# A change to a kernel

A Trainium2 kernel in raw Bass for eight cores. Each change is traced through the code before it is run; then its result is given, and at the end why.

## The inputs

From the reference program:

~~~python
kernel_name = 'mk_adj_preln_d1_adj_r2_00ff48'
_drawn_inputs = setup_inputs
def setup_inputs(seed: int=0):
    np.random.seed(seed)
    _w = jnp.asarray
    def _rec_inputs():
        import jax
        import jax.numpy as jnp
        _gk = jax.random.key(seed)
        x = 7.22e-05 + 1 * jax.random.normal(jax.random.fold_in(_gk, 1), (4096, 512), jnp.float32)
        _w = (1.0 + jnp.arange(4096, dtype=jnp.float32)) ** (-0.5)
        _w = _w / _w.mean()
        _pij = jnp.clip(0.00390625 * _w[:, None] * _w[None, :], 0.0, 1.0)
        _a = jax.random.uniform(jax.random.fold_in(_gk, 2), (4096, 4096)) < _pij
        _af = _a.astype(jnp.float32)
        adj = _af
        return (x, adj)
    x, adj = _rec_inputs()
    def _L0_gnn_setup():
        import jax, jax.numpy as jnp
        import numpy as np
        N = 4096
        D = 512
        key = jax.random.key(seed)
        ks = jax.random.split(key, 13)
        w_scale = 1.0 / np.sqrt(D)
        inp = {'query': jax.random.normal(ks[0], (N, D), dtype=jnp.float32), 'key': jax.random.normal(ks[1], (N, D), dtype=jnp.float32), 'value': jax.random.normal(ks[2], (N, D), dtype=jnp.float32), 'adj_matrix': jax.random.randint(ks[3], (N, N), 0, 2).astype(jnp.float32), 'Wq': jax.random.normal(ks[4], (D, D), dtype=jnp.float32) * w_scale, 'bq': jax.random.normal(ks[5], (D,), dtype=jnp.float32) * 0.01, 'Wk': jax.random.normal(ks[6], (D, D), dtype=jnp.float32) * w_scale, 'bk': jax.random.normal(ks[7], (D,), dtype=jnp.float32) * 0.01, 'Wv': jax.random.normal(ks[8], (D, D), dtype=jnp.float32) * w_scale, 'bv': jax.random.normal(ks[9], (D,), dtype=jnp.float32) * 0.01, 'Wm': jax.random.normal(ks[10], (D, D), dtype=jnp.float32) * w_scale, 'bm': jax.random.normal(ks[11], (D,), dtype=jnp.float32) * 0.01}
        return inp
    _L0_gnn_all = _L0_gnn_setup()
    _L0_gnn_in = {k: v for k, v in _L0_gnn_all.items() if k in ('key', 'value', 'Wq', 'bq', 'Wk', 'bk', 'Wv', 'bv', 'Wm', 'bm')}
    del _L0_gnn_all
    return {'x': x, 'adj': adj, 'L0_gnn_key': _L0_gnn_in['key'], 'L0_gnn_value': _L0_gnn_in['value'], 'L0_gnn_Wq': _L0_gnn_in['Wq'], 'L0_gnn_bq': _L0_gnn_in['bq'], 'L0_gnn_Wk': _L0_gnn_in['Wk'], 'L0_gnn_bk': _L0_gnn_in['bk'], 'L0_gnn_Wv': _L0_gnn_in['Wv'], 'L0_gnn_bv': _L0_gnn_in['bv'], 'L0_gnn_Wm': _L0_gnn_in['Wm'], 'L0_gnn_bm': _L0_gnn_in['bm']}
def setup_inputs(seed=0):
    import zlib
    import numpy as np
    out = dict(_drawn_inputs(seed))
    spreads = {}
    factors = {'L0_gnn_bq': 59.222, 'L0_gnn_bk': 64.0, 'L0_gnn_bv': 6.173, 'L0_gnn_bm': 5.768}
    for name, (base, spread) in spreads.items():
        noise = np.random.default_rng([zlib.crc32(name.encode()), seed]).standard_normal(out[name].shape)
        drawn = base * np.exp(spread * noise) if base else spread * noise
        out[name] = jnp.asarray(drawn.astype(out[name].dtype))
    for name, factor in factors.items():
        out[name] = (out[name] * factor).astype(out[name].dtype)
    return out
~~~

## The kernel

This version passes the check below. Parts that the changes do not touch are left out, as marked.

~~~python
from contextlib import ExitStack
import concourse.bass as bass
from concourse import mybir
ALU = mybir.AluOpType
ACT = mybir.ActivationFunctionType
F32 = mybir.dt.float32
F32R = mybir.dt.float32r
U32 = mybir.dt.uint32
AX = mybir.AxisListType
P = 128
CORES = 8
N = 4096
D = 512
ROWS = N // CORES
T = ROWS // P
KC = D // P
CHUNK = 512
C = N // CHUNK
SUBS = CHUNK // P
PAIRS = N // P // 2
FIRST = 10
ITEM = KC * CHUNK
HALF = ITEM // 2
WM, WV, WQ, WK = range(4)
UNSPLIT = 3
OPENING = 768
RAW = 4
SLOTS = 6
PARTS = ((0, 0), (0, 1), (1, 0))
PIECES = 2 * PAIRS
WEIGHT_SPLITS = [(i, k) for k in range(UNSPLIT, KC) for i in (WM, WV)] + [(i, k) for i in (WQ, WK) for k in range(KC)]
ORDER = {piece: n + 1 for n, piece in enumerate(WEIGHT_SPLITS)}
EPS = 1e-5
NORM_BY_DVE, NORM_BY_ACT = (0, 2), (1, 3)
STORES = [(t, slice(0, D)) for t in range(T - 1)] + [(T - 1, slice(n * D // 2, (n + 1) * D // 2)) for n in range(2)]
SCORE_DIV = float(N) ** 0.5
THRESHOLD = 1e-5 * SCORE_DIV
PENALTY = 1e9 * SCORE_DIV
STEEP = float(2.0 ** 71)
HIGHEST = 3.0e38
def build(nc, x, opening, opening_rest, weights, stream, adj_chunks, vecs_in, bm, out):
    with ExitStack() as ctx:
        sb = lambda name, shape, dt=F32: ctx.enter_context(nc.sbuf_tensor(name, shape, dt))
        sem = lambda name: ctx.enter_context(nc.semaphore(name))
        scores = sb("scores", [P, 2 * PAIRS, ROWS])
        raw = sb("raw", [P, RAW, HALF])
        parts = sb("parts", [P, SLOTS, 2, HALF], F32R)
        rows = sb("rows", [P, 2, T, CHUNK])
        hq = sb("hq", [P, KC, 2, ROWS], F32R)
        turned = sb("turned", [P, KC, 2, ROWS], F32R)
        m_parts = sb("m_parts", [P, KC, 2, D], F32R)
        lowest = sb("lowest", [P, 2, ROWS])
        sums = sb("sums", [P, 2, ROWS])
        row_bc = sb("row_bc", [P, ROWS])
        out_bias = sb("out_bias", [P, D])
        ident = sb("ident", [P, P])
        ones = sb("ones", [P, P])
        ones_hi = sb("ones_hi", [P, P], F32R)
        vecs = sb("vecs", [P, 3, KC])
        steep_bias = sb("steep_bias", [P, 1])
        bn = sb("bn", [P, T, 6])
        mean_var = sb("mean_var", [P, T, 2])
        rstd = sb("rstd", [P, T])
        newton = sb("newton", [P, T])
        std = sb("std", [P, T])
        eps_bias = sb("eps_bias", [P, 1])
        bq_bk = sb("bq_bk", [P, 1])
        bq_bk_parts = sb("bq_bk_parts", [P, KC])
        row_low = sb("row_low", [P, T])
        row_sum = sb("row_sum", [P, T])
        duo = [ctx.enter_context(nc.psum_tensor(f"duo{i}", [P, 2, 512], F32)) for i in range(2)]
        solo = [ctx.enter_context(nc.psum_tensor(f"solo{i}", [P, 512], F32)) for i in range(4)]
        head_in = [[sem(f"head_in{i}_{k}") for k in range(KC)] for i in range(4)]
        opening_in = [sem(f"opening_in{n}") for n in range(3)]
        x_in = [sem(f"x_in{t}") for t in range(T)]
        raw_in = [sem(f"raw_in{s}") for s in range(RAW)]
        adj_in = [sem(f"adj_in{s}") for s in range(2)]
        vecs_here, bm_here, x_again, stored = sem("vecs_here"), sem("bm_here"), sem("x_again"), sem("stored")
        weight_hi, weight_lo, piece_hi, piece_lo = sem("weight_hi"), sem("weight_lo"), sem("piece_hi"), sem("piece_lo")
        ident_zero, ident_ready, ones_ready, eps_ready, root_there, pool_set = (
            sem(s) for s in ("ident_zero", "ident_ready", "ones_ready", "eps_ready", "root_there", "pool_set"))
# ... lines 82 to 87 left out
        qk_ready, qk_hi, qk_lo = sem("qk_ready"), sem("qk_hi"), sem("qk_lo")
        c_parts, c_row, c_here = sem("c_parts"), sem("c_row"), sem("c_here")
        seeded, pair_ready, scored, abs_done, steep, masked, low_done = (
            sem(s) for s in ("seeded", "pair_ready", "scored", "abs_done", "steep", "masked", "low_done"))
        ones_split, bias_parts, bias_hi, bias_lo, bias_ready, bias_added, x_biased = (
            sem(s) for s in ("ones_split", "bias_parts", "bias_hi", "bias_lo", "bias_ready", "bias_added", "x_biased"))
        low_joined, low_turned, low_spread, low_bc = (
            sem(s) for s in ("low_joined", "low_turned", "low_spread", "low_bc"))
        shifted, exped, p_hi, p_lo, p_used, summed = (
            sem(s) for s in ("shifted", "exped", "p_hi", "p_lo", "p_used", "summed"))
        low_kept, low_gap, fade_ready, first_done, faded, sums_faded = (
            sem(s) for s in ("low_kept", "low_gap", "fade_ready", "first_done", "faded", "sums_faded"))
        sum_joined, sum_turned, sums_ready = sem("sum_joined"), sem("sum_turned"), sem("sums_ready")
        att_ready, att_hi, att_lo = sem("att_ready"), sem("att_hi"), sem("att_lo")
        out_ready, rows_out = sem("out_ready"), sem("rows_out")
        def bank(n):
            return duo[n // 2][:, n % 2, :] if n < 4 else solo[n - 4][:, :]
        ATT = (5, 6, 7, 0)
        OUT = (1, 2, 3, 4, 6)
        SUM_BANK = ATT[0]
        def raw_weight(i, k):
            return scores[:, PAIRS + (2 * k + i if i in (WM, WV) else 4 * i + k), :]
        first_slices = scores[:, PAIRS:PAIRS + 2, :].rearrange("p a b -> p (a b)")
        first_wm = first_slices[:, 0:OPENING].rearrange("p (h c) -> p h c", h=2)[:, :, 0:D // 2]
        def first_wv(d):
            at = d * OPENING // 2 + D // 2 if d < 2 else OPENING + (d - 2) * P
            return first_slices[:, at:at + P]
        def weight_part(i, part, k):
            slot, at = (0, i) if i in (WM, WV) else ((1 if i == WQ else 3) + k // 2, k % 2)
            return parts[:, slot, part, at * CHUNK:(at + 1) * CHUNK]
        def piece_part(s, part):
            return parts[:, (s + 5) % SLOTS, part, :]
        def weight_ready(eng, i, k):
            eng.wait_ge(weight_hi, ORDER[i, k])
            eng.wait_ge(weight_lo, ORDER[i, k])
        def piece_ready(eng, s):
            eng.wait_ge(piece_hi, s + 1)
            eng.wait_ge(piece_lo, s + 1)
        def bias_split(part):
            return turned[:, 0, part, :]
        def pair_of(g):
            return scores[:, 2 * g:2 * g + 2, :]
        def slot_of(g, part):
            home = hq if g // 2 % 2 else turned
            return home[:, 2 * g % KC:2 * g % KC + 2, part, :]
        def p_part(j, part):
            home = hq if j // 4 % 2 else turned
            return home[:, j % KC, part, :]
        def steep_of(g):
            if g < PAIRS - 3:
                return pair_of(g + 2)
            half = (g - (PAIRS - 3)) % 2
            return rows[:, 0, 2 * half:2 * half + 2, :]
        def both(ap):
            return ap.unsqueeze(1).broadcast_to([P, 2, ROWS])
        with nc.Block() as block:
            @block.sync
            def _(sp):
                def load_weight(i, k):
                    sp.dma_start(raw_weight(i, k), weights[bass.ts(KC * i + k, P), :]).then_inc(head_in[i][k], 16)
                def load_x(t):
                    sp.dma_start(rows[:, 0, t, :], x[bass.ts(t, P), :]).then_inc(x_in[t], 16)
                def load_piece(s):
                    if s >= RAW:
                        piece_ready(sp, s - RAW)
                    sp.dma_start(raw[:, s % RAW, :], stream[bass.ts(s, P), :]).then_inc(raw_in[s % RAW], 16)
                def load_adj(c):
                    if c == 0:
                        sp.wait_ge(normed, len(NORM_BY_DVE))
                        sp.wait_ge(normed_too, len(NORM_BY_ACT))
                    elif c == 1:
                        sp.wait_ge(h_turned, KC)
                    else:
                        sp.wait_ge(scored, 2 * (c - 1))
                    sp.dma_start(rows[:, c % 2, :, :].rearrange("p t m -> p (t m)"),
                                 adj_chunks[bass.ts(c, P), :]).then_inc(adj_in[c % 2], 16)
                for n in range(2):
                    sp.dma_start(first_slices[:, n * OPENING // 2:(n + 1) * OPENING // 2],
                                 opening[bass.ts(n, P), :]).then_inc(opening_in[n], 16)
                sp.dma_start(first_slices[:, OPENING:2 * D], opening_rest).then_inc(opening_in[2], 16)
                load_x(0)
                load_weight(WM, 1)
                load_weight(WV, 1)
                for t in range(1, T):
                    load_x(t)
                for k in range(2, KC):
                    load_weight(WM, k)
                    load_weight(WV, k)
                for i in (WQ, WK):
                    for k in range(KC):
                        load_weight(i, k)
                sp.dma_start(vecs[:, :, :].rearrange("p v k -> p (v k)"), vecs_in).then_inc(vecs_here, 16)
                load_piece(0)
                load_piece(1)
                load_adj(0)
                sp.dma_start(out_bias[:, :], bm.partition_broadcast(P)).then_inc(bm_here, 16)
                load_piece(2)
                load_piece(3)
                load_adj(1)
                for s in range(RAW, PIECES):
                    load_piece(s)
                    if s % 2 == 0 and 2 <= s // 2 - 2 < C:
                        load_adj(s // 2 - 2)
                sp.wait_ge(masked, PAIRS)
                sp.dma_start(rows[:, 0, :, :], x.rearrange("(t p) d -> p t d", p=P)).then_inc(x_again, 16)
                for n, (t, cut) in enumerate(STORES):
                    sp.wait_ge(rows_out, n + 1)
                    sp.dma_start(out[bass.ts(t, P), cut], rows[:, 1, t, cut]).then_inc(stored, 16)
                sp.wait_ge(stored, 16 * len(STORES))
            @block.tensor
            def _(pe):
                def three(to, w, m, start, stop, seeds=False):
                    for n, (a, b) in enumerate(PARTS):
                        last = nc.tensor.matmul(to, w(a), m(b), start=start and n == 0, stop=stop and n == len(PARTS) - 1,
                                                skip_group_check=seeds)
                    return last
                def m_product(k):
                    for d in range(KC):
                        cut = slice(d * P, (d + 1) * P)
                        if k == 0:
                            if d != 1:
                                pe.wait_ge(opening_in[min(d, 2)], 16)
                            for h in range(2):
                                if d == 0 and h == 1:
# ... lines 212 to 240 left out
                for k in range(KC):
# ... lines 242 to 244 left out
                    for o in range(KC):
# ... lines 246 to 249 left out
                        if k == KC - 1:
                            last.then_inc(q_ready, 1)
                for k in range(KC):
                    weight_ready(pe, WK, k)
                    pe.wait_ge(q_hi, k + 1)
                    pe.wait_ge(q_lo, k + 1)
                    if k == KC - 2:
                        pe.wait_ge(c_parts, 1)
                        pe.wait_ge(ones_ready, 1)
                        nc.tensor.matmul(bank(3), ones[:, :], row_bc[:, :], start=True, stop=True).then_inc(c_row, 1)
                    for e in range(KC):
                        if k == 0:
                            pe.wait_ge(m_lo, e + 1)
                        last = three(bank(4 + e), lambda a: weight_part(WK, a, k)[:, e * P:(e + 1) * P],
                                     lambda b: turned[:, k, b, :], k == 0, k == KC - 1)
                        if k == KC - 1:
                            last.then_inc(qk_ready, 1)
                def score_block(g, half):
                    for k in range(KC):
                        if g == 0 and half == 0:
                            pe.wait_ge(qk_hi, k + 1)
                            pe.wait_ge(qk_lo, k + 1)
                        at = k * 2 * P + half * P
                        last = three(duo[g % 2][:, half, :], lambda a: piece_part(g, a)[:, at:at + P],
                                     lambda b: hq[:, k, b, :], False, k == KC - 1, seeds=True)
                    return last
                def turn_low(n, to, low):
                    pe.wait_ge(low_joined, n)
                    for t in range(T):
                        last = nc.tensor.transpose(bank(to)[:, t * P:(t + 1) * P], low[:, t * P:(t + 1) * P], ident[:, :])
                    last.then_inc(low_turned, 1)
                def spread_low(n, to, spread):
                    pe.wait_ge(low_spread, n)
                    for t in range(T):
                        last = nc.tensor.transpose(bank(to)[:, t * P:(t + 1) * P], spread[:, t * P:(t + 1) * P], ident[:, :])
                    last.then_inc(low_bc, 1)
                for g in range(PAIRS):
                    piece_ready(pe, g)
                    pe.wait_ge(seeded, g + 1)
                    score_block(g, 0)
                    if g == 3:
                        pe.wait_ge(ones_split, 1)
                        pe.wait_ge(bias_hi, 1)
                        pe.wait_ge(bias_lo, 1)
                        nc.tensor.matmul(bank(5), ones_hi[:, :], bias_split(0), start=True, stop=False)
                        nc.tensor.matmul(bank(5), ones_hi[:, :], bias_split(1), start=False, stop=True).then_inc(bias_ready, 1)
                    if g == FIRST + 2:
                        spread_low(1, 4, scores[:, 2 * PAIRS - 1, :])
                    score_block(g, 1).then_inc(pair_ready, 1)
                    if g == FIRST + 1:
                        turn_low(1, 6, scores[:, 2 * PAIRS - 2, :])
                def block_times_values(j, d, start, stop, seeds):
                    at = j % 2 * D + d * P
                    return three(bank(ATT[d]), lambda a: piece_part(PAIRS + j // 2, a)[:, at:at + P],
                                 lambda b: p_part(j, b), start, stop, seeds)
                pe.wait_ge(scored, PAIRS - 1)
                pe.wait_ge(bias_added, 1)
                for g in range(PAIRS):
# ... lines 308 to 310 left out
                    if g in (FIRST - 1, PAIRS - 1):
                        for d in range(KC):
                            for h in range(2):
                                last = block_times_values(2 * g + h, d, False, h == 1, g >= FIRST)
                            last.then_inc(first_done if g == FIRST - 1 else att_ready, 1)
                        continue
                    for h in range(2):
                        for d in range(KC):
                            if g == FIRST and h == 0:
                                pe.wait_ge(faded, d + 1)
                            last = block_times_values(2 * g + h, d, g == 0 and h == 0, False, g >= FIRST)
                        if g == 6 and h == 1:
                            pe.wait_ge(scored, PAIRS)
                            turn_low(2, 2, scores[:, 0, :])
                        if g == 7 and h == 0:
                            spread_low(2, 1, scores[:, 1, :])
                    last.then_inc(p_used, 1)
                pe.wait_ge(shifted, PAIRS)
                for n, (t, cut) in enumerate(STORES):
                    for k in range(KC):
                        if n == 0:
                            pe.wait_ge(att_hi, k + 1)
                            pe.wait_ge(att_lo, k + 1)
                        last = three(bank(OUT[n])[:, cut], lambda a: turned[:, k, a, t * P:(t + 1) * P],
                                     lambda b: m_parts[:, k, b, cut], k == 0, k == KC - 1)
                    last.then_inc(out_ready, 1)
                    if n == 0:
                        pe.wait_ge(sum_joined, 1)
                        for t in range(T):
                            last = nc.tensor.transpose(bank(SUM_BANK)[:, t * P:(t + 1) * P], scores[:, 2, t * P:(t + 1) * P],
                                                       ident[:, :])
                        last.then_inc(sum_turned, 1)
            @block.scalar
            def _(act):
                def weight_to_hi(i, k):
                    act.wait_ge(head_in[i][k], 16)
                    nc.scalar.activation(weight_part(i, 0, k), raw_weight(i, k), ACT.Copy).then_inc(weight_hi, 1)
                def used_up(eng, g):
                    if g >= FIRST - 1:
                        eng.wait_ge(first_done, KC)
                    eng.wait_ge(p_used, g + 1 if g < FIRST - 1 else g)
                def piece_to_hi(s):
                    act.wait_ge(raw_in[s % RAW], 16 * (s // RAW + 1))
                    if s == 1:
                        act.wait_ge(m_ready, KC)
                    elif 2 <= s < 4:
                        act.wait_ge(q_ready, KC)
                    elif 4 <= s < 6:
                        act.wait_ge(qk_ready, KC)
                    elif 6 <= s < SLOTS + PAIRS:
                        act.wait_ge(pair_ready, s - SLOTS + 1)
                    elif s >= SLOTS + PAIRS:
                        used_up(act, s - SLOTS - PAIRS)
                    nc.scalar.activation(piece_part(s, 0), raw[:, s % RAW, :], ACT.Copy).then_inc(piece_hi, 1)
                def seed(g):
                    if g >= 2:
                        act.wait_ge(scored, g - 1)
                    nc.scalar.activation(duo[g % 2][:, :, :], both(row_bc[:, :]), ACT.Copy).then_inc(seeded, 1)
                def steepen(g):
                    act.wait_ge(scored, g + 1)
                    if g >= 2:
                        act.wait_ge(masked, g - 1)
                    nc.scalar.activation(steep_of(g), pair_of(g), ACT.Abs).then_inc(abs_done, 1)
                    act.wait_ge(abs_done, g + 1)
                    nc.scalar.activation(steep_of(g), steep_of(g), ACT.Relu, bias=steep_bias[:, :], scale=-STEEP).then_inc(steep, 1)
                def exp_pair(g):
                    act.wait_ge(shifted, g + 1)
                    nc.scalar.activation(pair_of(g), pair_of(g), ACT.Exp, scale=-1.0 / SCORE_DIV).then_inc(exped, 1)
                def prob_hi(g):
                    act.wait_ge(exped, g + 1)
                    if g == 0:
                        act.wait_ge(qk_ready, KC)
                    elif g == 2:
                        act.wait_ge(pair_ready, PAIRS)
                    if g >= 4:
                        used_up(act, g - 4)
                    nc.scalar.activation(slot_of(g, 0), pair_of(g), ACT.Copy).then_inc(p_hi, 1)
                act.wait_ge(eps_ready, 1)
                nc.scalar.activation(std[:, 0:1], eps_bias[:, :], ACT.Sqrt).then_inc(root_there, 1)
                act.wait_ge(ones_ready, 1)
                nc.scalar.activation(ones_hi[:, :], ones[:, :], ACT.Copy).then_inc(ones_split, 1)
                act.wait_ge(root_there, 1)
                act.wait_ge(var_ready, T)
                nc.scalar.activation(std[:, :], mean_var[:, :, 1], ACT.Sqrt, bias=eps_bias[:, :]).then_inc(std_ready, 1)
                act.wait_ge(rstd_ready, 1)
                for t in NORM_BY_ACT:
                    nc.scalar.activation(rows[:, 1, t, :], rows[:, 0, t, :], ACT.Identity, bias=newton[:, t:t + 1],
# ... lines 398 to 420 left out
                piece_to_hi(3)
                act.wait_ge(c_row, 1)
                nc.scalar.activation(row_bc[:, :], bank(3), ACT.Copy).then_inc(c_here, 1)
                act.wait_ge(c_here, 1)
                seed(0)
                seed(1)
                for e in range(KC):
                    act.wait_ge(qk_ready, e + 1)
                    nc.scalar.activation(hq[:, e, 0, :], bank(4 + e), ACT.Copy).then_inc(qk_hi, 1)
                act.wait_ge(pool_set, 1)
                for i in range(PAIRS):
                    if i >= 1:
                        if i + 1 < PAIRS:
                            seed(i + 1)
                    if i >= FIRST + 4:
                        prob_hi(i - FIRST - 4)
                    if i >= 1:
                        steepen(i - 1)
                    if i >= FIRST + 3:
                        exp_pair(i - FIRST - 3)
                    piece_to_hi(i + 4)
                    if i == 1:
                        act.wait_ge(qk_ready, KC)
                        act.wait_ge(bias_parts, 1)
                        nc.scalar.activation(bias_split(0), sums[:, 1, :], ACT.Copy).then_inc(bias_hi, 1)
                steepen(PAIRS - 1)
                for g in range(PAIRS):
                    if g + 2 < PAIRS:
                        prob_hi(g + 2)
                    if g == 7:
                        act.wait_ge(low_bc, 2)
                        act.wait_ge(seeded, PAIRS)
                        nc.scalar.activation(row_bc[:, :], bank(1), ACT.Copy).then_inc(low_kept, 1)
                    if g + 3 < PAIRS:
                        exp_pair(g + 3)
                    if PAIRS + g + 4 < PIECES:
                        piece_to_hi(PAIRS + g + 4)
                    if g == 8:
                        act.wait_ge(low_gap, 1)
                        nc.scalar.activation(row_bc[:, :], row_bc[:, :], ACT.Exp, scale=-1.0 / SCORE_DIV).then_inc(fade_ready, 1)
                for k in range(KC):
                    act.wait_ge(att_ready, k + 1)
                    nc.scalar.activation(turned[:, k, 0, :], bank(ATT[k]), ACT.Copy).then_inc(att_hi, 1)
            @block.vector
            def _(dve):
                steps = [0]
                def link(ins):
                    steps[0] += 1
                    ins.then_inc(dve_step, 1)
                    dve.wait_ge(dve_step, steps[0])
                def less_hi(to, lo_sem, x, dt_hi):
                    nc.vector.tensor_tensor(to, x, dt_hi.bitcast(F32), ALU.subtract).then_inc(lo_sem, 1)
                def weight_to_lo(i, k):
                    dve.wait_ge(weight_hi, ORDER[i, k])
                    less_hi(weight_part(i, 1, k), weight_lo, raw_weight(i, k), weight_part(i, 0, k))
                def piece_to_lo(s):
                    dve.wait_ge(piece_hi, s + 1)
                    less_hi(piece_part(s, 1), piece_lo, raw[:, s % RAW, :], piece_part(s, 0))
# ... lines 479 to 521 left out
                for o in range(1, KC):
                    last = nc.vector.scalar_tensor_tensor(out=row_bc[:, :], in0=bank(o), scalar=vecs[:, 1, o:o + 1],
                                                          in1=row_bc[:, :], op0=ALU.mult, op1=ALU.add)
                    if o < KC - 1:
                        link(last)
                last.then_inc(c_parts, 1)
                to = sums[:, 1, :]
                link(nc.vector.tensor_scalar(to.rearrange("p (h c) -> p h c", h=2), first_wm, vecs[:, 2, 0:1], None, ALU.mult))
                for k in range(1, KC):
                    last = nc.vector.scalar_tensor_tensor(out=to, in0=raw_weight(WM, k), scalar=vecs[:, 2, k:k + 1], in1=to,
                                                          op0=ALU.mult, op1=ALU.add)
                    if k < KC - 1:
                        link(last)
                last.then_inc(bias_parts, 1)
                piece_to_lo(1)
                for e in range(KC):
                    dve.wait_ge(qk_hi, e + 1)
                    less_hi(hq[:, e, 1, :], qk_lo, bank(4 + e), hq[:, e, 0, :])
                piece_to_lo(2)
                def with_adj(g):
                    c = g // 2
                    dve.wait_ge(pair_ready, g + 1)
                    dve.wait_ge(adj_in[c % 2], 16 * (c // 2 + 1))
                    if g == PAIRS - 1:
                        dve.wait_ge(low_bc, 1)
                    if 2 <= g < PAIRS - 1:
                        dve.wait_ge(masked, g - 1)
                    nc.vector.tensor_tensor(pair_of(g), duo[g % 2][:, :, :], rows[:, c % 2, 2 * (g % 2):2 * (g % 2) + 2, :],
                                            ALU.mult).then_inc(scored, 1)
                def mask(g):
                    dve.wait_ge(steep, g + 1)
                    nc.vector.scalar_tensor_tensor(out=pair_of(g), in0=steep_of(g), scalar=PENALTY, in1=pair_of(g),
                                                   op0=ALU.min, op1=ALU.subtract).then_inc(masked, 1)
                def lower(g):
                    dve.wait_ge(masked, g + 1)
                    if g:
                        dve.wait_ge(low_done, g)
                    else:
                        dve.wait_ge(pool_set, 1)
                    nc.vector.tensor_tensor(lowest[:, :, :], lowest[:, :, :], pair_of(g), ALU.min).then_inc(low_done, 1)
                def join_low(g, to):
                    dve.wait_ge(low_done, g + 1)
                    nc.vector.tensor_tensor(to, lowest[:, 0, :], lowest[:, 1, :], ALU.min).then_inc(low_joined, 1)
                def low_of_rows(n, frm, to):
                    dve.wait_ge(low_turned, n)
                    link(nc.vector.tensor_reduce(row_low[:, :], bank(frm).rearrange("p (t m) -> p t m", t=T), AX.X, ALU.min))
                    nc.vector.tensor_copy(to.rearrange("p (t m) -> p t m", t=T),
                                          row_low[:, :].unsqueeze(2).broadcast_to([P, T, P])).then_inc(low_spread, 1)
                def shift(g):
                    first = g < FIRST
                    dve.wait_ge(low_bc, 1 if first else 2)
                    if not first:
                        dve.wait_ge(low_kept, 1)
                    dve.wait_ge(masked, g + 1)
                    nc.vector.tensor_tensor(pair_of(g), pair_of(g), both(bank(4 if first else 1)), ALU.subtract).then_inc(shifted, 1)
                def prob_lo(g):
                    dve.wait_ge(p_hi, g + 1)
                    less_hi(slot_of(g, 1), p_lo, pair_of(g), slot_of(g, 0))
                def add_up(g):
                    dve.wait_ge(exped, g + 1)
                    if g == 1:
                        dve.wait_ge(bias_ready, 1)
                    else:
                        dve.wait_ge(summed, g - 1)
                    if g == FIRST:
                        dve.wait_ge(sums_faded, 1)
                    nc.vector.tensor_tensor(sums[:, :, :], pair_of(0) if g == 1 else sums[:, :, :], pair_of(g),
                                            ALU.add).then_inc(summed, 1)
                def fade_sums():
                    dve.wait_ge(fade_ready, 1)
                    dve.wait_ge(summed, FIRST - 1)
                    nc.vector.tensor_tensor(sums[:, :, :], sums[:, :, :], both(row_bc[:, :]), ALU.mult).then_inc(sums_faded, 1)
                def fade(d):
                    dve.wait_ge(fade_ready, 1)
                    dve.wait_ge(first_done, d + 1)
                    nc.vector.tensor_tensor(bank(ATT[d]), bank(ATT[d]), row_bc[:, :], ALU.mult).then_inc(faded, 1)
                def att_to_lo(k):
                    dve.wait_ge(att_hi, k + 1)
                    less_hi(turned[:, k, 1, :], att_lo, bank(ATT[k]), turned[:, k, 0, :])
                for i in range(PAIRS):
                    if i >= 1:
                        with_adj(i - 1)
                    if i == FIRST + 2:
                        low_of_rows(1, 6, scores[:, 2 * PAIRS - 1, :])
                    if i >= 2:
                        mask(i - 2)
                        if i - 2 < FIRST:
                            lower(i - 2)
                    if i >= FIRST + 4:
                        prob_lo(i - FIRST - 4)
                    if i == FIRST + 1:
                        join_low(FIRST - 1, scores[:, 2 * PAIRS - 2, :])
                    if i == 2:
                        dve.wait_ge(bias_hi, 1)
                        less_hi(bias_split(1), bias_lo, sums[:, 1, :], bias_split(0))
                    if i == 4:
                        dve.wait_ge(bias_ready, 1)
                        dve.wait_ge(bm_here, 16)
                        nc.vector.tensor_tensor(out_bias[:, :], bank(5), out_bias[:, :], ALU.add).then_inc(bias_added, 1)
                    if i >= FIRST + 2:
                        shift(i - FIRST - 2)
                    piece_to_lo(i + 3)
                with_adj(PAIRS - 1)
                mask(PAIRS - 2)
                prob_lo(2)
                shift(4)
                piece_to_lo(PAIRS + 3)
                mask(PAIRS - 1)
                shift(5)
                prob_lo(3)
                lower(FIRST)
                piece_to_lo(PAIRS + 4)
                for g in range(2, 5):
                    shift(g + 4)
                    prob_lo(g + 2)
                    lower(FIRST + g - 1)
                    piece_to_lo(PAIRS + g + 3)
                shift(9)
                prob_lo(7)
                lower(PAIRS - 2)
                piece_to_lo(PAIRS + 8)
                add_up(1)
                lower(PAIRS - 1)
                join_low(PAIRS - 1, scores[:, 0, :])
                prob_lo(8)
                piece_to_lo(PAIRS + 9)
                low_of_rows(2, 2, scores[:, 1, :])
                prob_lo(9)
                piece_to_lo(PAIRS + 10)
                shift(10)
                shift(11)
                nc.vector.tensor_tensor(row_bc[:, :], bank(4), row_bc[:, :], ALU.subtract).then_inc(low_gap, 1)
                prob_lo(10)
                shift(12)
                piece_to_lo(PAIRS + 11)
                add_up(2)
                prob_lo(11)
                shift(13)
                fade(0)
                piece_to_lo(PAIRS + 12)
                fade(1)
                fade(2)
                fade(3)
                prob_lo(12)
                shift(14)
                piece_to_lo(PAIRS + 13)
                add_up(3)
                prob_lo(13)
                shift(15)
                piece_to_lo(PAIRS + 14)
                add_up(4)
                add_up(5)
                prob_lo(14)
                piece_to_lo(PAIRS + 15)
                add_up(6)
                add_up(7)
# ... lines 678 to 701 left out
                    dve.wait_ge(out_ready, n + 1)
                    nc.vector.scalar_tensor_tensor(out=rows[:, 1, t, cut], in0=bank(OUT[n])[:, cut], scalar=row_sum[:, t:t + 1],
                                                   in1=rows[:, 0, t, cut], op0=ALU.mult, op1=ALU.add).then_inc(rows_out, 1)
            @block.gpsimd
            def _(pool):
                nc.gpsimd.memset(eps_bias[:, :], EPS).then_inc(eps_ready, 1)
                nc.gpsimd.memset(ones[:, :], 1.0).then_inc(ones_ready, 1)
                nc.gpsimd.memset(ident[:, :], 0.0).then_inc(ident_zero, 1)
                pool.wait_ge(ident_zero, 1)
                nc.gpsimd.affine_select(out=ident[:, :], in_=ident[:, :], compare_op=ALU.not_equal, fill=1.0,
                                        base=0, pattern=[[-1, P]], channel_multiplier=1).then_inc(ident_ready, 1)
                nc.gpsimd.memset(steep_bias[:, :], STEEP * THRESHOLD)
                nc.gpsimd.memset(lowest[:, :, :], HIGHEST).then_inc(pool_set, 1)
def kernel(x, adj, L0_gnn_key, L0_gnn_value, L0_gnn_Wq, L0_gnn_bq, L0_gnn_Wk, L0_gnn_bk, L0_gnn_Wv, L0_gnn_bv,
           L0_gnn_Wm, L0_gnn_bm):
# ... lines 717 to 731 left out
    for core in range(CORES):
# ... lines 733 to 738 left out
    args = [nc.dram_tensor(k, a.shape, mb.dt.from_np(a.dtype), kind="ExternalInput").ap() for k, a in in_maps[0].items()]
    args.append(nc.dram_tensor("out", (ROWS, D), mb.dt.from_np(np.dtype("float32")), kind="ExternalOutput").ap())
# ... lines 741 to 744 left out
~~~

## The check

Each version is built for the chip and then run in the instruction-level simulator with its race detector on. The run must end, and the outputs must be finite and agree with the reference within bounds. A version can fail by a data race, a semaphore race, a deadlock, NaN or inf, wrong values, a read of memory that it has not written, or a refusal by the build. The simulator fills memory that was never written with NaN and refuses most reads of bytes that still belong to an earlier tile.

## Change 1, to the kernel above

~~~diff
--- before.py
+++ after.py
@@ -39,6 +39,7 @@
 STEEP = float(2.0 ** 71)
 HIGHEST = 3.0e38
 def build(nc, x, opening, opening_rest, weights, stream, adj_chunks, vecs_in, bm, out):
+    low_line = nc.dram_tensor("low_line", (ROWS,), F32, kind="Internal").ap()
     with ExitStack() as ctx:
         sb = lambda name, shape, dt=F32: ctx.enter_context(nc.sbuf_tensor(name, shape, dt))
         sem = lambda name: ctx.enter_context(nc.semaphore(name))
@@ -52,9 +53,9 @@
         lowest = sb("lowest", [P, 2, ROWS])
         sums = sb("sums", [P, 2, ROWS])
         row_bc = sb("row_bc", [P, ROWS])
+        first_low = sb("first_low", [P, ROWS])
         out_bias = sb("out_bias", [P, D])
         ident = sb("ident", [P, P])
-        ones = sb("ones", [P, P])
         ones_hi = sb("ones_hi", [P, P], F32R)
         vecs = sb("vecs", [P, 3, KC])
         steep_bias = sb("steep_bias", [P, 1])
@@ -68,6 +69,7 @@
         bq_bk_parts = sb("bq_bk_parts", [P, KC])
         row_low = sb("row_low", [P, T])
         row_sum = sb("row_sum", [P, T])
+        ones = sums[:, 0, 0:P]
         duo = [ctx.enter_context(nc.psum_tensor(f"duo{i}", [P, 2, 512], F32)) for i in range(2)]
         solo = [ctx.enter_context(nc.psum_tensor(f"solo{i}", [P, 512], F32)) for i in range(4)]
         head_in = [[sem(f"head_in{i}_{k}") for k in range(KC)] for i in range(4)]
@@ -91,8 +93,8 @@
             sem(s) for s in ("seeded", "pair_ready", "scored", "abs_done", "steep", "masked", "low_done"))
         ones_split, bias_parts, bias_hi, bias_lo, bias_ready, bias_added, x_biased = (
             sem(s) for s in ("ones_split", "bias_parts", "bias_hi", "bias_lo", "bias_ready", "bias_added", "x_biased"))
-        low_joined, low_turned, low_spread, low_bc = (
-            sem(s) for s in ("low_joined", "low_turned", "low_spread", "low_bc"))
+        low_joined, low_turned, low_spread, low_bc, low_known, low_lined, low_here = (
+            sem(s) for s in ("low_joined", "low_turned", "low_spread", "low_bc", "low_known", "low_lined", "low_here"))
         shifted, exped, p_hi, p_lo, p_used, summed = (
             sem(s) for s in ("shifted", "exped", "p_hi", "p_lo", "p_used", "summed"))
         low_kept, low_gap, fade_ready, first_done, faded, sums_faded = (
@@ -138,6 +140,8 @@
                 return pair_of(g + 2)
             half = (g - (PAIRS - 3)) % 2
             return rows[:, 0, 2 * half:2 * half + 2, :]
+        def by_tiles(tile):
+            return tile[:, :].rearrange("p (m t) -> p t m", t=T)
         def both(ap):
             return ap.unsqueeze(1).broadcast_to([P, 2, ROWS])
         with nc.Block() as block:
@@ -188,6 +192,11 @@
                     load_piece(s)
                     if s % 2 == 0 and 2 <= s // 2 - 2 < C:
                         load_adj(s // 2 - 2)
+                    if s == FIRST + 8:
+                        sp.wait_ge(low_known, 1)
+                        sp.dma_start(low_line.rearrange("(p t) -> p t", t=T), row_low[:, :]).then_inc(low_lined, 16)
+                        sp.wait_ge(low_lined, 16)
+                        sp.dma_start(first_low[:, :], low_line.partition_broadcast(P)).then_inc(low_here, 16)
                 sp.wait_ge(masked, PAIRS)
                 sp.dma_start(rows[:, 0, :, :], x.rearrange("(t p) d -> p t d", p=P)).then_inc(x_again, 16)
                 for n, (t, cut) in enumerate(STORES):
@@ -256,7 +265,7 @@
                     if k == KC - 2:
                         pe.wait_ge(c_parts, 1)
                         pe.wait_ge(ones_ready, 1)
-                        nc.tensor.matmul(bank(3), ones[:, :], row_bc[:, :], start=True, stop=True).then_inc(c_row, 1)
+                        nc.tensor.matmul(bank(3), ones, row_bc[:, :], start=True, stop=True).then_inc(c_row, 1)
                     for e in range(KC):
                         if k == 0:
                             pe.wait_ge(m_lo, e + 1)
@@ -278,8 +287,8 @@
                     for t in range(T):
                         last = nc.tensor.transpose(bank(to)[:, t * P:(t + 1) * P], low[:, t * P:(t + 1) * P], ident[:, :])
                     last.then_inc(low_turned, 1)
-                def spread_low(n, to, spread):
-                    pe.wait_ge(low_spread, n)
+                def spread_low(to, spread):
+                    pe.wait_ge(low_spread, 1)
                     for t in range(T):
                         last = nc.tensor.transpose(bank(to)[:, t * P:(t + 1) * P], spread[:, t * P:(t + 1) * P], ident[:, :])
                     last.then_inc(low_bc, 1)
@@ -293,8 +302,6 @@
                         pe.wait_ge(bias_lo, 1)
                         nc.tensor.matmul(bank(5), ones_hi[:, :], bias_split(0), start=True, stop=False)
                         nc.tensor.matmul(bank(5), ones_hi[:, :], bias_split(1), start=False, stop=True).then_inc(bias_ready, 1)
-                    if g == FIRST + 2:
-                        spread_low(1, 4, scores[:, 2 * PAIRS - 1, :])
                     score_block(g, 1).then_inc(pair_ready, 1)
                     if g == FIRST + 1:
                         turn_low(1, 6, scores[:, 2 * PAIRS - 2, :])
@@ -319,11 +326,11 @@
                             if g == FIRST and h == 0:
                                 pe.wait_ge(faded, d + 1)
                             last = block_times_values(2 * g + h, d, g == 0 and h == 0, False, g >= FIRST)
-                        if g == 6 and h == 1:
+                        if g == 7 and h == 0:
                             pe.wait_ge(scored, PAIRS)
                             turn_low(2, 2, scores[:, 0, :])
-                        if g == 7 and h == 0:
-                            spread_low(2, 1, scores[:, 1, :])
+                        if g == 7 and h == 1:
+                            spread_low(1, scores[:, 1, :])
                     last.then_inc(p_used, 1)
                 pe.wait_ge(shifted, PAIRS)
                 for n, (t, cut) in enumerate(STORES):
@@ -388,7 +395,7 @@
                 act.wait_ge(eps_ready, 1)
                 nc.scalar.activation(std[:, 0:1], eps_bias[:, :], ACT.Sqrt).then_inc(root_there, 1)
                 act.wait_ge(ones_ready, 1)
-                nc.scalar.activation(ones_hi[:, :], ones[:, :], ACT.Copy).then_inc(ones_split, 1)
+                nc.scalar.activation(ones_hi[:, :], ones, ACT.Copy).then_inc(ones_split, 1)
                 act.wait_ge(root_there, 1)
                 act.wait_ge(var_ready, T)
                 nc.scalar.activation(std[:, :], mean_var[:, :, 1], ACT.Sqrt, bias=eps_bias[:, :]).then_inc(std_ready, 1)
@@ -432,12 +439,12 @@
                     if i >= 1:
                         if i + 1 < PAIRS:
                             seed(i + 1)
-                    if i >= FIRST + 4:
-                        prob_hi(i - FIRST - 4)
+                    if i >= FIRST + 5:
+                        prob_hi(i - FIRST - 5)
                     if i >= 1:
                         steepen(i - 1)
-                    if i >= FIRST + 3:
-                        exp_pair(i - FIRST - 3)
+                    if i >= FIRST + 4:
+                        exp_pair(i - FIRST - 4)
                     piece_to_hi(i + 4)
                     if i == 1:
                         act.wait_ge(qk_ready, KC)
@@ -445,14 +452,14 @@
                         nc.scalar.activation(bias_split(0), sums[:, 1, :], ACT.Copy).then_inc(bias_hi, 1)
                 steepen(PAIRS - 1)
                 for g in range(PAIRS):
-                    if g + 2 < PAIRS:
-                        prob_hi(g + 2)
-                    if g == 7:
-                        act.wait_ge(low_bc, 2)
+                    if g == 8:
+                        act.wait_ge(low_bc, 1)
                         act.wait_ge(seeded, PAIRS)
                         nc.scalar.activation(row_bc[:, :], bank(1), ACT.Copy).then_inc(low_kept, 1)
-                    if g + 3 < PAIRS:
-                        exp_pair(g + 3)
+                    if g + 1 < PAIRS:
+                        prob_hi(g + 1)
+                    if g + 2 < PAIRS:
+                        exp_pair(g + 2)
                     if PAIRS + g + 4 < PIECES:
                         piece_to_hi(PAIRS + g + 4)
                     if g == 8:
@@ -542,8 +549,6 @@
                     c = g // 2
                     dve.wait_ge(pair_ready, g + 1)
                     dve.wait_ge(adj_in[c % 2], 16 * (c // 2 + 1))
-                    if g == PAIRS - 1:
-                        dve.wait_ge(low_bc, 1)
                     if 2 <= g < PAIRS - 1:
                         dve.wait_ge(masked, g - 1)
                     nc.vector.tensor_tensor(pair_of(g), duo[g % 2][:, :, :], rows[:, c % 2, 2 * (g % 2):2 * (g % 2) + 2, :],
@@ -562,18 +567,27 @@
                 def join_low(g, to):
                     dve.wait_ge(low_done, g + 1)
                     nc.vector.tensor_tensor(to, lowest[:, 0, :], lowest[:, 1, :], ALU.min).then_inc(low_joined, 1)
-                def low_of_rows(n, frm, to):
+                def low_of_rows(n, frm):
                     dve.wait_ge(low_turned, n)
-                    link(nc.vector.tensor_reduce(row_low[:, :], bank(frm).rearrange("p (t m) -> p t m", t=T), AX.X, ALU.min))
+                    if n == 2:
+                        dve.wait_ge(low_lined, 16)
+                    nc.vector.tensor_reduce(row_low[:, :], bank(frm).rearrange("p (t m) -> p t m", t=T), AX.X,
+                                            ALU.min).then_inc(low_known, 1)
+                def widen_low(to):
+                    dve.wait_ge(low_known, 2)
                     nc.vector.tensor_copy(to.rearrange("p (t m) -> p t m", t=T),
                                           row_low[:, :].unsqueeze(2).broadcast_to([P, T, P])).then_inc(low_spread, 1)
                 def shift(g):
-                    first = g < FIRST
-                    dve.wait_ge(low_bc, 1 if first else 2)
-                    if not first:
+                    dve.wait_ge(masked, g + 1)
+                    if g < FIRST:
+                        dve.wait_ge(low_here, 16)
+                        for half in range(2):
+                            block = scores[:, 2 * g + half, :].rearrange("p (t m) -> p t m", t=T)
+                            last = nc.vector.tensor_tensor(block, block, by_tiles(first_low), ALU.subtract)
+                    else:
                         dve.wait_ge(low_kept, 1)
-                    dve.wait_ge(masked, g + 1)
-                    nc.vector.tensor_tensor(pair_of(g), pair_of(g), both(bank(4 if first else 1)), ALU.subtract).then_inc(shifted, 1)
+                        last = nc.vector.tensor_tensor(pair_of(g), pair_of(g), both(bank(1)), ALU.subtract)
+                    last.then_inc(shifted, 1)
                 def prob_lo(g):
                     dve.wait_ge(p_hi, g + 1)
                     less_hi(slot_of(g, 1), p_lo, pair_of(g), slot_of(g, 0))
@@ -602,13 +616,13 @@
                     if i >= 1:
                         with_adj(i - 1)
                     if i == FIRST + 2:
-                        low_of_rows(1, 6, scores[:, 2 * PAIRS - 1, :])
+                        low_of_rows(1, 6)
                     if i >= 2:
                         mask(i - 2)
                         if i - 2 < FIRST:
                             lower(i - 2)
-                    if i >= FIRST + 4:
-                        prob_lo(i - FIRST - 4)
+                    if i >= FIRST + 5:
+                        prob_lo(i - FIRST - 5)
                     if i == FIRST + 1:
                         join_low(FIRST - 1, scores[:, 2 * PAIRS - 2, :])
                     if i == 2:
@@ -618,57 +632,56 @@
                         dve.wait_ge(bias_ready, 1)
                         dve.wait_ge(bm_here, 16)
                         nc.vector.tensor_tensor(out_bias[:, :], bank(5), out_bias[:, :], ALU.add).then_inc(bias_added, 1)
-                    if i >= FIRST + 2:
-                        shift(i - FIRST - 2)
+                    if i >= FIRST + 3:
+                        shift(i - FIRST - 3)
                     piece_to_lo(i + 3)
                 with_adj(PAIRS - 1)
+                prob_lo(1)
                 mask(PAIRS - 2)
+                shift(3)
+                piece_to_lo(PAIRS + 3)
                 prob_lo(2)
+                mask(PAIRS - 1)
                 shift(4)
-                piece_to_lo(PAIRS + 3)
-                mask(PAIRS - 1)
-                shift(5)
-                prob_lo(3)
                 lower(FIRST)
                 piece_to_lo(PAIRS + 4)
-                for g in range(2, 5):
-                    shift(g + 4)
-                    prob_lo(g + 2)
+                for g in range(2, 6):
+                    prob_lo(g + 1)
+                    shift(g + 3)
                     lower(FIRST + g - 1)
                     piece_to_lo(PAIRS + g + 3)
-                shift(9)
                 prob_lo(7)
-                lower(PAIRS - 2)
-                piece_to_lo(PAIRS + 8)
-                add_up(1)
                 lower(PAIRS - 1)
                 join_low(PAIRS - 1, scores[:, 0, :])
+                shift(9)
+                piece_to_lo(PAIRS + 9)
                 prob_lo(8)
-                piece_to_lo(PAIRS + 9)
-                low_of_rows(2, 2, scores[:, 1, :])
+                add_up(1)
+                low_of_rows(2, 2)
+                widen_low(scores[:, 1, :])
+                piece_to_lo(PAIRS + 10)
                 prob_lo(9)
-                piece_to_lo(PAIRS + 10)
                 shift(10)
+                dve.wait_ge(low_kept, 1)
+                nc.vector.tensor_tensor(row_bc[:, :].rearrange("p (t m) -> p t m", t=T), by_tiles(first_low),
+                                        row_bc[:, :].rearrange("p (t m) -> p t m", t=T), ALU.subtract).then_inc(low_gap, 1)
                 shift(11)
-                nc.vector.tensor_tensor(row_bc[:, :], bank(4), row_bc[:, :], ALU.subtract).then_inc(low_gap, 1)
+                piece_to_lo(PAIRS + 11)
                 prob_lo(10)
                 shift(12)
-                piece_to_lo(PAIRS + 11)
-                add_up(2)
+                for d in range(KC):
+                    fade(d)
+                piece_to_lo(PAIRS + 12)
                 prob_lo(11)
                 shift(13)
-                fade(0)
-                piece_to_lo(PAIRS + 12)
-                fade(1)
-                fade(2)
-                fade(3)
+                piece_to_lo(PAIRS + 13)
+                add_up(2)
                 prob_lo(12)
                 shift(14)
-                piece_to_lo(PAIRS + 13)
+                piece_to_lo(PAIRS + 14)
                 add_up(3)
                 prob_lo(13)
                 shift(15)
-                piece_to_lo(PAIRS + 14)
                 add_up(4)
                 add_up(5)
                 prob_lo(14)
@@ -705,7 +718,7 @@
             @block.gpsimd
             def _(pool):
                 nc.gpsimd.memset(eps_bias[:, :], EPS).then_inc(eps_ready, 1)
-                nc.gpsimd.memset(ones[:, :], 1.0).then_inc(ones_ready, 1)
+                nc.gpsimd.memset(ones, 1.0).then_inc(ones_ready, 1)
                 nc.gpsimd.memset(ident[:, :], 0.0).then_inc(ident_zero, 1)
                 pool.wait_ge(ident_zero, 1)
                 nc.gpsimd.affine_select(out=ident[:, :], in_=ident[:, :], compare_op=ALU.not_equal, fill=1.0,
~~~

### Trace

1. Hunks in order.
 - `low_line`: a DRAM line of 512 floats.
 - `first_low` [128,512] is added, and `ones` becomes `sums[:, 0, 0:P]`.
 - Semaphores `low_known`, `low_lined`, `low_here` are added, and so is a view `by_tiles`.
 - SP: after piece 18, `row_low` goes to DRAM and back as a broadcast.
 - PE: `ones` operand; `spread_low` loses its number; the first spread (bank 4) is removed; `turn_low(2, ...)` moves to g=7 h=0 and the spread to g=7 h=1.
 - ACT: `prob_hi` and `exp_pair` come one pair later; the `row_bc` copy moves to g=8.
 - DVE: `with_adj(15)` loses its `low_bc` wait; `low_of_rows` is split, with `widen_low` new; `shift` is rewritten; the tail is reordered.
 - Pool: the memset of `ones` goes to the alias.

2. Space, in bytes per partition. scores 65536, raw 16384, parts 49152, rows 16384, hq 16384, turned 16384, m_parts 16384 give 196608. lowest 4096, sums 4096, row_bc 2048, first_low 2048, out_bias 2048, ident 512, ones_hi 512 give 211968. The small tensors add 284, or about 480 when padded to 32 bytes each, so at most 212448. The Trainium skill's SBUF page gives about 208 KiB usable, 212992. It fits by a few hundred bytes.

3. Can `sums` be written while `ones` is still needed? Printed readers are the ACT copy to `ones_hi` and the PE matmul into bank 3. Bias work writes `sums[:, 1, :]`, which is the other half. The first write of half 0 is `add_up(1)`, which waits `bias_ready`. PE raises that after waiting `ones_split` and after its bank 3 matmul. Both readers are covered. Readers in left-out lines cannot be judged.

4. DRAM round trip. `low_line` index p*4+t holds `row_low[p, t]`, the minimum of row t*128+p. `by_tiles` ("p (m t) -> p t m") gives at (t, m) the element m*4+t, so it lines up with column t*128+m. SP waits `low_known` 1 before the store and `low_lined` 16 before the broadcast. The second reduce into `row_low` waits `low_lined` 16, so it cannot overtake the read. `shift(0)` waits `low_here` 16.

5. Removed wait in `with_adj(15)`. It protected blocks 30 and 31. Block 31 is no longer scratch. Block 30 is read by PE `turn_low(1, ...)`, and DVE waits `low_turned` 1 in `low_of_rows(1, 6)` at i=12, before `with_adj(15)`. The removed protection is replaced.

6. Could SP's new wait deadlock? After piece 18 and `load_adj(7)` (which needs `scored` 12), SP waits `low_known` 1. DVE at i=12 runs `with_adj(11)`, then `low_of_rows(1, 6)`, needing PE g=11 only. Piece 18 needs pieces_hi/lo up to 14, done at ACT i=10 and DVE i=11. At i=13 `shift(0)` waits for the round trip, which depends on nothing later. ACT i=14 runs `exp_pair(0)`, ACT i=15 runs `prob_hi(0)`, and DVE i=15 runs `prob_lo(0)`. No cycle up to here.

7. Tail order. `prob_lo(1)` needs ACT g=0 `prob_hi(1)`, after `exp_pair(1)` at i=15, after `shift(1)` at i=14. Before it ACT needs `steepen(15)`, hence `scored` 16, which DVE issued just before. Middle: `prob_lo(5)` needs `exp_pair(5)` at ACT g=3, needing `shift(5)`, which the previous trip of the DVE loop did. Last: `prob_lo(8)` needs `exp_pair(8)`, ACT g=6, after `shift(8)` in the loop's g=5. ACT g=8 waits `low_bc` 1, from PE g=7 h=1, which needs `widen_low`; DVE reaches that after `prob_lo(8)` and `add_up(1)`, neither needing ACT g=8. `prob_lo(9)` comes after `widen_low`. No deadlock is visible.

8. Scratch over pair 0. The second low uses `scores[:, 0, :]` and `scores[:, 1, :]`, the two halves of `pair_of(0)`. Who still needs pair 0? `add_up(1)` reads it: `pair_of(0) if g == 1`. Old order: `add_up(1)`, `lower(PAIRS - 1)`, `join_low(PAIRS - 1, scores[:, 0, :])`. New order:
 `lower(PAIRS - 1)`, `join_low(PAIRS - 1, scores[:, 0, :])`, `shift(9)`, `piece_to_lo(PAIRS + 9)`, `prob_lo(8)`, `add_up(1)`.
 So `join_low` overwrites the exponentials of block 0 with the running minimum, and `add_up(1)` then takes that minimum as probabilities. The sum of block 0 never enters `sums`, on any schedule.

9. Is the new read after write ordered? `join_low` increments `low_joined`, which only PE awaits, at g=7 h=0. DVE waits between it and `add_up(1)`:
 - `shift(9)`: `masked` 10, `low_here` 16, both earlier.
 - `piece_to_lo(25)`: `piece_hi` 26, from ACT after `used_up(3)`, p_used 4.
 - `prob_lo(8)`: `p_hi` 9, from ACT after `used_up(4)` and `exped` 9.
 - `add_up(1)`: `exped` 2 and `bias_ready` 1.
 p_used 5 comes from PE g=4, before the turn. None of them follows `join_low`'s completion. The write and the read touch the same 2 KiB on one engine with no semaphore between. The Trainium skill's VectorE page says the drain does not make a same-engine read-after-write safe and that a semaphore or an intervening op removes the staleness on the chip; ops do intervene, so silicon would read the minimum. The printed code, however, puts a semaphore on its own such dependences (`link`, `dve.wait_ge(low_done, g)`, `dve.wait_ge(summed, g - 1)`) even at a distance, which fits a detector that asks for a wait.

10. PE's transpose of block 0 only reads, and `widen_low` writes block 1 after `add_up(1)`, behind its wait for `low_known` 2, which the reduce in `low_of_rows(2, 2)`, issued after `add_up(1)`, raises, so nothing else there conflicts.

11. New `shift` halves: only the second increments `shifted`. VectorE is strict FIFO per the Trainium skill, and the halves are disjoint, so the count covers both. Bank 1: ACT copies it before `low_kept`, and `shift(10)` waits that, so the engines do not meet. `low_gap` waits `low_kept` and reads `first_low` minus `row_bc`, the old sign. Bank 2 is written after `scored` 16, past its last read.

12. Weighing. The certain fault is pair 0's first half being clobbered before `add_up(1)`. It appears first as an unordered write and read of `scores[:, 0, :]` at `add_up(1)`; if the detector accepts engine order, the row sums are wrong at the end. The race is met earlier in the run, so a data race is forecast, with wrong values as the alternative.

Verdict before the run: it fails with a data race (chance of passing: 3 in 100).

### Result

The version failed with a data race.

~~~text
RaceCondition: Single-core race (core 0)
READ(scores) without proper synchronization with prior op WRITE(scores) which is DVE instruction #154, but this READ is only synchronized with DVE instructions through #153.
Prior Instruction I-2110 : DVE TensorTensor wait:S[low_done]>=16 out=[dt.float32@scores_set:[[16384, 128], [1, 512]]] in=[dt.float32@lowest_set:[[1024, 128], [1, 512]], dt.float32@lowest_set+512:[[1024, 128], [1, 512]]] op=AluOpType.min  update:S[low_joined]++1
Current Instruction I-2121 : DVE TensorTensor wait:S[bias_ready]>=1 out=[dt.float32@sums_set:[[1024, 128], [1, 1024]]] in=[dt.float32@scores_set:[[16384, 128], [1, 1024]], dt.float32@scores_set+1024:[[16384, 128], [1, 1024]]] op=AluOpType.add  update:S[summed]++1
~~~

## Trying a fix

Steps 8 and 9 found this fault: I-2110, DVE #154, is `join_low(PAIRS - 1, scores[:, 0, :])`, and I-2121 is `add_up(1)` reading the same block, ordered only through #153. The read must come first; a wait alone would feed the minimum into `sums`.

~~~diff
--- before.py
+++ after.py
@@ -652,4 +652,5 @@
                     piece_to_lo(PAIRS + g + 3)
                 prob_lo(7)
+                add_up(1)
                 lower(PAIRS - 1)
                 join_low(PAIRS - 1, scores[:, 0, :])
@@ -657,5 +658,4 @@
                 piece_to_lo(PAIRS + 9)
                 prob_lo(8)
-                add_up(1)
                 low_of_rows(2, 2)
                 widen_low(scores[:, 1, :])
~~~

With `add_up(1)` ahead of `lower(PAIRS - 1)` and `join_low`, the sum reads pairs 0 and 1 as exponentials, in the order of the passing kernel. Its waits, `exped` 2 and `bias_ready` 1, are met without anything later in the tail, so no deadlock arises, and the `summed` counts stay the same. The remaining risk is a second fault that the race hid, in the DRAM round trip, the two-part `shift` or a left-out reader of `ones`. The printed waits cover the first two. Chance of passing: 88 in 100.

The patched version passed the check.

The pass confirms that `add_up(1)` ahead of `join_low` clears the race and the values, with the tail's waits all met; the patched version was not run on a chip. It cures the fault, since block 0's exponentials are summed before the scratch write. Of the change it gives up only the later place of `add_up(1)`. By the printed waits, moving `join_low` to just after `add_up(1)`, with a wait for `summed` 1 ahead of it, should mend it too, with a later turn; that was not run.

## Why change 1 failed

The rule that decides comes from the message: a read needs a synchronised path from the earlier write, even on one engine. Here the write is also misplaced, so with the scratch in `scores[:, 0, :]` order has to be mended and not only a wait added. In the passing kernel `add_up(1)` stood before `lower(PAIRS - 1)` and the join, and that order, with the join's wait for `low_done` 16, kept block 0 whole until it was summed.

A chip would be harmed (not run). The VectorE page ties the staleness to consecutive ops and says one intervening op removes it; four intervene here (the two halves of `shift(9)`, `piece_to_lo(PAIRS + 9)` and `prob_lo(8)`), so the chip would sum the minimum in place of block 0's probabilities.

The trace in hindsight. The forecast was right, and by the real cause. Step 8 decided it by setting the old and new order of `add_up(1)` and `join_low` side by side. Step 9 listed the waits between them, and its counts recount correctly.

Step 7 has a false phrase: `shift(5)`, "which the previous trip of the DVE loop did". `shift(5)` is in trip g=2 and `prob_lo(5)` in trip g=4, two trips later; the order it supports still holds.

Step 9's view that the detector wants a wait even at a distance was an inference, which the message confirms. Step 3 left open the left-out lines about `ones`. The patched version keeps the alias, the DRAM round trip, the split `shift` and the rest of the tail order, so the check accepts those together.

To carry over. When a tail is reordered in a kernel that reuses dead blocks as scratch, find for each scratch write the last readers of the old contents. Check that a reader on the same engine still comes first in issue order and is covered by a wait or an explicit drain ahead of the write (here the wait for `low_done` 16), and that the write is ordered by a semaphore after a reader on another engine. Then check that every later read of the new contents, on the same engine or another, is ordered after the write by a wait on a count that is reached only once the write is complete (its own increment or, as with the two halves of `shift`, that of a later compute instruction of its engine) or, on the same engine, by an explicit drain.
